# GNN kernel: one shared buffer for both layers' sums with split zeroing, fused aggregate bias, and reordered engine schedules

A Trainium2 kernel in raw Bass, reviewed for correctness before it was run.

## The reference

~~~python
import numpy as np
import jax
import jax.numpy as jnp
def _softmax(x, axis=-1):
    return jax.nn.softmax(x, axis=axis)
def _gelu(x):
    return jax.nn.gelu(x, approximate=True)
def _silu(x):
    return jax.nn.silu(x)
def _sigmoid(x):
    return jax.nn.sigmoid(x)
def _layernorm(x, axis=-1, eps=1e-05):
    m = jnp.mean(x, axis=axis, keepdims=True)
    v = jnp.var(x, axis=axis, keepdims=True)
    return (x - m) / jnp.sqrt(v + eps)
def _scatter_add(tgt, idx, src, axis=0):
    return tgt.at[idx].add(src)
def _segment_sum(src, seg, n):
    return jax.ops.segment_sum(src, seg, n)
kernel_name = 'mk_gnn_preln_d2_gnn_r8_861c34'
def setup_inputs(seed: int=0):
    np.random.seed(seed)
    _w = jnp.asarray
    def _rec_inputs():
        import jax
        import jax.numpy as jnp
        _gk = jax.random.key(seed)
        x = -0.000202 + 1 * jax.random.normal(jax.random.fold_in(_gk, 1), (6250, 128), jnp.float32)
        _s = jax.random.randint(jax.random.fold_in(_gk, 2), (100000,), 0, 6250, jnp.int32)
        _d = jax.random.randint(jax.random.fold_in(_gk, 3), (100000,), 0, 6250, jnp.int32)
        _loop = jnp.arange(6250, dtype=jnp.int32)
        src = jnp.concatenate([_s, _d, _loop])
        dst = jnp.concatenate([_d, _s, _loop])
        _o = jnp.argsort(dst, stable=True)
        src = src[_o]
        dst = dst[_o]
        edge_attr_64 = -8.4373e-05 + 1.00001 * jax.random.normal(jax.random.fold_in(_gk, 12), (206250, 64), jnp.float32)
        return (x, src, dst, edge_attr_64)
    x, src, dst, edge_attr_64 = _rec_inputs()
    def _L0_gnn_setup():
        import jax, jax.numpy as jnp
        import numpy as np
        N_NODES = 6250
        N_EDGES = 100000
        D = 128
        key = jax.random.key(seed)
        kx, ke, kw = jax.random.split(key, 3)
        x = jax.random.normal(kx, (N_NODES, D), dtype=jnp.float32)
        edge_index = jax.random.randint(ke, (2, N_EDGES), 0, N_NODES, dtype=jnp.int64)
        W = jax.random.normal(kw, (D, D), dtype=jnp.float32) / np.sqrt(D)
        return {'x': x, 'edge_index': edge_index, 'W': W}
    _L0_gnn_all = _L0_gnn_setup()
    _L0_gnn_in = {k: v for k, v in _L0_gnn_all.items() if k in ('W',)}
    del _L0_gnn_all
    def _L1_gnn_setup():
        import jax, jax.numpy as jnp
        import numpy as np
        N_NODES = 6250
        N_EDGES = 100000
        NODE_DIM = 128
        EDGE_DIM = 64
        HID = 256
        LN_EPS = 1e-05
        key = jax.random.key(seed)
        ks = jax.random.split(key, 16)
        def lin(k, fan_in, fan_out):
            bound = 1.0 / np.sqrt(fan_in)
            kw, kb = jax.random.split(k)
            W = jax.random.uniform(kw, (fan_in, fan_out), jnp.float32, -bound, bound)
            b = jax.random.uniform(kb, (fan_out,), jnp.float32, -bound, bound)
            return (W, b)
        W1, b1 = lin(ks[0], 2 * NODE_DIM + EDGE_DIM, HID)
        W2, b2 = lin(ks[1], HID, NODE_DIM)
        U1, b3 = lin(ks[2], 2 * NODE_DIM, HID)
        U2, b4 = lin(ks[3], HID, NODE_DIM)
        return {'node_features': jax.random.normal(ks[4], (N_NODES, NODE_DIM), jnp.float32), 'edge_features': jax.random.normal(ks[5], (N_EDGES, EDGE_DIM), jnp.float32), 'W1': W1, 'b1': b1, 'W2': W2, 'b2': b2, 'U1': U1, 'b3': b3, 'U2': U2, 'b4': b4, 'gamma': jnp.ones((NODE_DIM,), jnp.float32), 'beta': jnp.zeros((NODE_DIM,), jnp.float32), 'src': jax.random.randint(ks[6], (N_EDGES,), 0, N_NODES), 'dst': jax.random.randint(ks[7], (N_EDGES,), 0, N_NODES)}
    _L1_gnn_all = _L1_gnn_setup()
    _L1_gnn_in = {k: v for k, v in _L1_gnn_all.items() if k in ('W1', 'b1', 'W2', 'b2', 'U1', 'b3', 'U2', 'b4', 'gamma', 'beta')}
    del _L1_gnn_all
    return {'x': x, 'src': src, 'dst': dst, 'edge_attr_64': edge_attr_64, 'L0_gnn_W': _L0_gnn_in['W'], 'L1_gnn_W1': _L1_gnn_in['W1'], 'L1_gnn_b1': _L1_gnn_in['b1'], 'L1_gnn_W2': _L1_gnn_in['W2'], 'L1_gnn_b2': _L1_gnn_in['b2'], 'L1_gnn_U1': _L1_gnn_in['U1'], 'L1_gnn_b3': _L1_gnn_in['b3'], 'L1_gnn_U2': _L1_gnn_in['U2'], 'L1_gnn_b4': _L1_gnn_in['b4'], 'L1_gnn_gamma': _L1_gnn_in['gamma'], 'L1_gnn_beta': _L1_gnn_in['beta']}
def reference(x, src, dst, edge_attr_64, L0_gnn_W, L1_gnn_W1, L1_gnn_b1, L1_gnn_W2, L1_gnn_b2, L1_gnn_U1, L1_gnn_b3, L1_gnn_U2, L1_gnn_b4, L1_gnn_gamma, L1_gnn_beta):
    import jax
    import jax.numpy as jnp
    def _L0_gnn_ref(x, edge_index, W):
        import jax, jax.numpy as jnp
        import numpy as np
        N_NODES = 6250
        N_EDGES = 100000
        D = 128
        N = x.shape[0]
        loops = jnp.arange(N, dtype=edge_index.dtype)
        row = jnp.concatenate([edge_index[0], loops])
        col = jnp.concatenate([edge_index[1], loops])
        h = x @ W
        deg = jax.ops.segment_sum(jnp.ones_like(col, dtype=x.dtype), col, num_segments=N)
        deg_inv_sqrt = jnp.where(deg > 0, jax.lax.rsqrt(jnp.maximum(deg, 1.0)), 0.0)
        norm = deg_inv_sqrt[row] * deg_inv_sqrt[col]
        msgs = norm[:, None] * h[row]
        out = jax.ops.segment_sum(msgs, col, num_segments=N)
        return jnp.tanh(out) + x
    def _L1_gnn_ref(node_features, edge_features, W1, b1, W2, b2, U1, b3, U2, b4, gamma, beta, src, dst):
        import jax, jax.numpy as jnp
        import numpy as np
        N_NODES = 6250
        N_EDGES = 100000
        NODE_DIM = 128
        EDGE_DIM = 64
        HID = 256
        LN_EPS = 1e-05
        N = node_features.shape[0]
        msg_in = jnp.concatenate([node_features[src], node_features[dst], edge_features], axis=-1)
        m = jax.nn.gelu(msg_in @ W1 + b1, approximate=False) @ W2 + b2
        msum = jax.ops.segment_sum(m, dst, num_segments=N)
        cnt = jax.ops.segment_sum(jnp.ones((m.shape[0],), m.dtype), dst, num_segments=N)
        agg = msum / jnp.maximum(cnt, 1.0)[:, None]
        comb = jnp.concatenate([node_features, agg], axis=-1)
        upd = jax.nn.gelu(comb @ U1 + b3, approximate=False) @ U2 + b4
        x = upd + node_features
        mu = jnp.mean(x, axis=-1, keepdims=True)
        var = jnp.mean(jnp.square(x - mu), axis=-1, keepdims=True)
        return (x - mu) / jnp.sqrt(var + LN_EPS) * gamma + beta
    edge_index = jnp.stack([src, dst])
    h = jnp.maximum(_layernorm(x, axis=-1), 0.0)
    x = x + _L0_gnn_ref(h, edge_index, L0_gnn_W)
    h = jnp.maximum(_layernorm(x, axis=-1), 0.0)
    x = x + _L1_gnn_ref(h, edge_attr_64, L1_gnn_W1, L1_gnn_b1, L1_gnn_W2, L1_gnn_b2, L1_gnn_U1, L1_gnn_b3, L1_gnn_U2, L1_gnn_b4, L1_gnn_gamma, L1_gnn_beta, src, dst)
    return x
_drawn_inputs = setup_inputs
def setup_inputs(seed=0):
    import zlib
    import numpy as np
    out = dict(_drawn_inputs(seed))
    spreads = {'L1_gnn_gamma': (1.0, 0.2), 'L1_gnn_beta': (0.0, 0.1)}
    factors = {'edge_attr_64': 8.0,
     'L1_gnn_W1': 7.545,
     'L1_gnn_b1': 42.659,
     'L1_gnn_W2': 6.707,
     'L1_gnn_b2': 64.0,
     'L1_gnn_b3': 32.894,
     'L1_gnn_b4': 8.0}
    for name, (base, spread) in spreads.items():
        noise = np.random.default_rng([zlib.crc32(name.encode()), seed]).standard_normal(out[name].shape)
        drawn = base * np.exp(spread * noise) if base else spread * noise
        out[name] = jnp.asarray(drawn.astype(out[name].dtype))
    for name, factor in factors.items():
        out[name] = (out[name] * factor).astype(out[name].dtype)
    return out
~~~

## The kernel before

This version passed the check below.

Parts that the change does not touch are left out, as marked.

~~~python
from contextlib import ExitStack
import concourse.bass as bass
import numpy as np
from concourse import mybir
F32 = mybir.dt.float32
F32R = mybir.dt.float32r
BF16 = mybir.dt.bfloat16
I32 = mybir.dt.int32
I16 = mybir.dt.int16
ALU = mybir.AluOpType
ACT = mybir.ActivationFunctionType
AX = mybir.AxisListType
P = 128
N = 6250
E = 206250
D = 128
ED = 64
H = 256
EPS = 1e-5
BLOCKS = -(-N // P)
NPAD = BLOCKS * P
TW = 2
TILE = TW * P
TILES = -(-E // TILE)
GROWS = TILES * TW
U = 8
HALF = U // 2
REAL = TILES + BLOCKS - 1
ITERS = -(-REAL // U)
CHUNKS = -(-ITERS * U // P)
SPAD = CHUNKS * P
SLOTS = U * TW
RING = 4
LAG = 2
LCOLS = -(-GROWS // P)
GB = 7
GROUPS = BLOCKS // GB
assert GROUPS * GB == BLOCKS
UB = 4
UNITS = -(-BLOCKS // UB)
LAST = BLOCKS - (UNITS - 1) * UB
# ... lines 42 to 54 left out
def gnn_program(nc, x, step_src_dst, dst_rows, row_last, tile_last, ef_t, W, W1, b1, W2, b2, U1, b3,
                U2, b4, gamma, beta, out):
    y_dram = nc.dram_tensor("y_table", [NPAD, D], F32).ap()
    a_dram = nc.dram_tensor("a_table", [NPAD, H], F32).ap()
    rel_dram = nc.dram_tensor("rel_rows", [SPAD, TILE], BF16).ap()
    x1_dram = nc.dram_tensor("x1_spill", [P, BLOCKS * D], F32).ap()
    h2b_dram = nc.dram_tensor("h2b_spill", [P, BLOCKS * D], F32).ap()
    degree_dram = nc.dram_tensor("degree_spill", [2, NPAD], F32).ap()
    h2t_dram = nc.dram_tensor("h2t_spill", [P, NPAD], F32).ap()
    ctx = ExitStack()
    def sem(name):
        return ctx.enter_context(nc.semaphore(name))
    def place(stack, name, shape, dt):
        return stack.enter_context(nc.sbuf_tensor(name, shape, dt))
    def blocks_table(engine, row, first, count, most):
        _, values = nc.values_load_multi_w_load_instructions(
            row[0:1, bass.ds(first, count)], engines=[engine.engine], min_val=0, max_val=most,
            skip_runtime_bounds_check_because="clamped where it is written")
        return values
    with ctx:
# ... lines 75 to 121 left out
            srcf = place(area, "srcf", [P, CHUNKS, TILE], F32)
        with ExitStack() as area:
            w2_sb = place(area, "w2_sb", [P, 2, D], F32)
            u1_sb = place(area, "u1_sb", [P, 2, H], F32)
            u2_sb = place(area, "u2_sb", [P, 2, D], F32)
            deg_in = [place(area, f"deg_in{i}", [P, 2, UB * P], F32) for i in range(2)]
            h2b_in = [place(area, f"h2b_in{i}", [P, UB, D], F32) for i in range(2)]
            h2t_in = [place(area, f"h2t_in{i}", [P, UB * P], F32) for i in range(2)]
            x1_in = [place(area, f"x1_in{i}", [P, UB, D], F32) for i in range(2)]
            bias2 = [place(area, f"bias2{i}", [P, UB * P], F32) for i in range(2)]
            aggt = [place(area, f"aggt{i}", [P, UB * P], F32) for i in range(2)]
            hidt = [place(area, f"hidt{i}", [P, 2, UB, P], F32) for i in range(2)]
            zz = [place(area, f"zz{i}", [P, UB, D], F32) for i in range(2)]
            zsq = place(area, "zsq", [P, UB, D], F32)
            zn = [place(area, f"zn{i}", [P, UB, D], F32) for i in range(2)]
            out_sb = [place(area, f"out_sb{i}", [P, UB, D], F32) for i in range(2)]
            zmean = place(area, "zmean", [P, BLOCKS], F32)
            zvar = place(area, "zvar", [P, BLOCKS], F32)
            zrstd = place(area, "zrstd", [P, BLOCKS], F32)
        bhl = place(ctx, "bhl", [P, BLOCKS, 2, H], F32R)
        with ExitStack() as area:
            xh = place(area, "xh", [P, BLOCKS, D], F32)
            sum0 = place(area, "sum0", [P, BLOCKS, D], F32)
        sum1 = place(ctx, "sum1", [P, BLOCKS, 2, P], F32)
        with ExitStack() as area:
            relf = place(area, "relf", [P, CHUNKS, TILE], F32)
            relb_rows = place(area, "relb_rows", [P, CHUNKS, TILE], BF16)
        with ExitStack() as area:
            onehot_0 = [place(area, f"onehot_0{i}", [P, HALF * TW, P], F32) for i in range(2)]
            g0 = place(area, "g0", [P, SLOTS, D], F32)
        with ExitStack() as area:
            w_sb = place(area, "w_sb", [P, D], F32)
            w1ab = place(area, "w1ab", [P, 2, H], F32)
# ... lines 155 to 175 left out
        bank = [ctx.enter_context(nc.psum_tensor(f"bank{i}", [P, 512], F32)) for i in range(8)]
        def width(n):
            return UB if n < UNITS - 1 else LAST
        def of(n):
            return slice(n * UB, n * UB + width(n))
        def nodes(n):
# ... lines 182 to 184 left out
        def setup():
# ... lines 186 to 208 left out
            with nc.Block() as block:
                @block.sync
                def _(sp):
                    sp.dma_start(last_c[:], row_last).then_inc(row_last_in, 16)
                    sp.dma_start(last_i[:], tile_last.to_broadcast([P, TILES])).then_inc(tile_last_in, 16)
                    for g in range(GROUPS):
                        sp.dma_start(xh[:, group(g)], x[g * GB * P:(g + 1) * GB * P, :].rearrange("(b p) f -> p b f", p=P)).then_inc(x_in[g], 16)
                    sp.wait_ge(relf_ready, 2)
                    sp.dma_start(rel_dram.rearrange("(k p) e -> p k e", p=P), relb_rows[:]).then_inc(rel_stored, 16)
                    for g in range(GROUPS):
                        sp.wait_ge(y_ready, g + 1)
                        sp.dma_start(y_dram[g * GB * P:(g + 1) * GB * P, :].rearrange("(b p) f -> p b f", p=P),
                                     sum0[:, group(g), :]).then_inc(y_stored, 16)
                    sp.wait_ge(degree_out, 1)
                    sp.dma_start(degree_dram.rearrange("k (b p) -> (k b) p", p=P), degree_rows[0:2 * BLOCKS]).then_inc(degree_stored, 16)
# ... lines 224 to 247 left out
                def _(act):
                    for b in range(BLOCKS):
                        if b % GB == 0:
                            act.wait_ge(x_in[b // GB], 16)
                        last = nc.scalar.activation(sum0[:, b, :], xh[:, b, :], ACT.Copy, accum_out=mean[:, b:b + 1])
                    last.then_inc(x_stats, 1)
                    act.wait_ge(x_mean, 1)
                    for b in range(BLOCKS):
                        last = nc.scalar.activation(sum0[:, b, :], xh[:, b, :], ACT.Square, bias=mean[:, b:b + 1],
                                                    accum_out=rstd[:, b:b + 1])
                    last.then_inc(x_var, 1)
                    act.wait_ge(x_var, 1)
                    nc.scalar.activation(rstd[:], rstd[:], ACT.Sqrt, bias=eps_t[:], scale=1.0 / D).then_inc(x_std, 1)
                    def tables(groups):
                        for n in groups:
# ... lines 263 to 278 left out
                def _(dve):
# ... lines 280 to 292 left out
                    nc.vector.tensor_tensor(hi_below[:], per_block(hi_c[:], BLOCKS), per_column(iota_n[:, 0:BLOCKS], LCOLS),
                                            ALU.is_lt).then_inc(below_ready, 1)
                    nc.vector.tensor_scalar(ident[:], iota_n[:], iota_p[:], None, ALU.is_equal).then_inc(constants, 1)
                    dve.wait_ge(tile_last_in, 16)
                    nc.vector.tensor_copy(lastf[:, 0:TILES], last_i[:])
# ... lines 298 to 301 left out
                    dve.wait_ge(iotas, 5)
                    nc.vector.tensor_scalar(stair[:], iota_s[:], small[:, 2:3], None, ALU.is_gt).then_inc(stair_ready, 1)
                    dve.wait_ge(below_sum, 1)
                    nc.vector.tensor_copy(row_idx[:], bank[5][:, 0:BLOCKS]).then_inc(row_known, 1)
# ... lines 306 to 313 left out
                    dve.sem_inc(steps_known, 1)
                    nc.vector.tensor_scalar(shift[:], iota_n[:], 1.0, iota_p[:], ALU.add, ALU.is_equal)
                    nc.vector.tensor_scalar(wrap[:], iota_n[:], float(1 - P), iota_p[:], ALU.add, ALU.is_equal).then_inc(constants, 1)
                    for k in range(row_banks):
                        w = min(512, SPAD - 512 * k)
                        at = slice(512 * k, 512 * k + w)
                        link(nc.vector.tensor_scalar(c_row[:, at], bank[k][0:1, 0:w], float(BLOCKS - 1), None, ALU.min))
                        link(nc.vector.tensor_tensor(lastf[32:33, 0:w], iota_s[32:33, at], bank[k][32:33, 0:w], ALU.subtract))
                        link(nc.vector.tensor_scalar(t_row[:, at], lastf[32:33, 0:w], float(TILES - 1), 0.0, ALU.min, ALU.max))
                    dve.wait_ge(steps_in, 16 * CHUNKS)
                    nc.vector.tensor_copy(srcf[:], step_i[:, :, 0, :]).then_inc(srcf_ready, 1)
                    nc.vector.tensor_tensor(relf[:], step_i[:, :, 1, :], per_block(c_col[:], TILE), ALU.add).then_inc(relf_ready, 1)
                    dve.wait_ge(relf_ready, 1)
                    nc.vector.tensor_copy(relb_rows[:], relf[:]).then_inc(relf_ready, 1)
                    def search(g):
                        dve.wait_ge(row_dst_in[g], 16 * GB)
                        link(nc.vector.tensor_tensor(before[:, group(g)], row_dst[:, group(g)], per_block(node[:, group(g)], P), ALU.is_lt))
                        nc.vector.tensor_reduce(inrow[:, group(g)], before[:, group(g)], AX.X, ALU.add).then_inc(searched, 1)
                    dve.wait_ge(x_stats, 1)
                    nc.vector.tensor_scalar(mean[:], mean[:], -1.0 / D, None, ALU.mult).then_inc(x_mean, 1)
                    for g in range(GROUPS - 4):
                        search(g)
                    dve.wait_ge(x_std, 1)
                    link(nc.vector.reciprocal(rstd[:], rstd[:]))
                    nc.vector.tensor_tensor(mean[:], mean[:], rstd[:], ALU.mult).then_inc(x_rstd, 1)
                    for g in range(GROUPS - 4, GROUPS - 1):
                        search(g)
                    dve.wait_ge(x_norm, 1)
                    nc.vector.tensor_tensor(xh[:], xh[:], sum0[:], ALU.add)
                    search(GROUPS - 1)
                    dve.wait_ge(searched, GROUPS)
                    nc.vector.scalar_tensor_tensor(first[:, 0:BLOCKS], rowf[:], float(P), inrow[:], ALU.mult, ALU.add).then_inc(first_ready, 1)
                    dve.wait_ge(next_ready, 1)
                    link(nc.vector.tensor_tensor(count[:], bank[6][:, 0:BLOCKS], first[:, 0:BLOCKS], ALU.subtract))
                    nc.vector.tensor_scalar(dis[:], count[:], 1.0, 1.0, ALU.add, ALU.max).then_inc(deg_ready, 1)
                    link(nc.vector.tensor_scalar(degree[:, 0], count[:], 1.0, None, ALU.max))
                    link(nc.vector.reciprocal(degree[:, 0], degree[:, 0]))
                    nc.vector.tensor_scalar(degree[:, 1], count[:], 1.0, None, ALU.min).then_inc(degree_ready, 1)
                    dve.wait_ge(deg_root, 1)
                    link(nc.vector.reciprocal(dis[:], dis[:]))
                    for g in range(GROUPS):
                        nc.vector.tensor_tensor(sum0[:, group(g)], sum0[:, group(g)], per_block(dis[:, group(g)], D), ALU.mult).then_inc(y_ready, 1)
                @block.tensor
                def _(pe):
# ... lines 358 to 386 left out
        def layer0():
# ... lines 388 to 391 left out
            with nc.Block() as block:
                @block.gpsimd
                def _(pool):
                    gathers(pool, g0, y_dram, idx_ready, scattered, begun)
                @block.scalar
# ... lines 397 to 453 left out
        def middle():
# ... lines 455 to 477 left out
            with nc.Block() as block:
# ... lines 479 to 503 left out
                @block.gpsimd
                def _(pool):
                    def scale(n):
                        if n >= 2:
                            pool.wait_ge(turned, n - 1)
                        nc.gpsimd.tensor_tensor(t0[n % 2][:, 0:width(n)], sum0[:, of(n)], per_block(dis[:, of(n)], D),
                                                ALU.mult).then_inc(scaled, 1)
                    def residuals(n):
                        pool.wait_ge(normed, n + 1)
                        pool.wait_ge(weights, 80)
                        nc.gpsimd.tensor_tensor(xh[:, of(n)], xh[:, of(n)], per_column(beta_bc[:], width(n)), ALU.add).then_inc(x1b_ready, 1)
                        if n >= 2:
                            pool.wait_ge(h2b_stored[n % 2], stores(n - 2))
                        nc.gpsimd.tensor_tensor(h2b[n % 2][:, 0:width(n)], h2[n % 2][:, 0:width(n)],
                                                per_column(b4_bc[:], width(n)), ALU.add).then_inc(h2b_ready, 1)
                    def invert(n):
                        pool.wait_ge(var_ready, n + 1)
                        nc.gpsimd.tensor_tensor(rstd[:, of(n)], rstd[:, of(n)], power[:, 0:width(n)], ALU.pow).then_inc(rstd_ready, 1)
                        pool.wait_ge(rstd_ready, n + 1)
                        nc.gpsimd.tensor_tensor(mean[:, of(n)], mean[:, of(n)], rstd[:, of(n)], ALU.mult).then_inc(shift_ready, 1)
                    pipeline((scale, -1), (residuals, 2), (invert, 1))
                @block.scalar
                def _(act):
# ... lines 527 to 531 left out
                    def turn_out(n):
# ... lines 533 to 535 left out
                        nc.scalar.copy(flat(t0t[:, 0:width(n)]), bank[0][:, 0:width(n) * P]).then_inc(turned_out, 1)
                    def squares(n):
                        act.wait_ge(mean_ready, n + 1)
                        if n >= 1:
                            act.wait_ge(squares_ready, n)
                        for k in range(width(n)):
                            b = n * UB + k
                            last = nc.scalar.activation(squared[:, k, :], xh[:, b, :], ACT.Square, bias=mean[:, b:b + 1],
                                                        accum_out=rstd[:, b:b + 1])
                        last.then_inc(squares_ready, 1)
                    def split_b(n):
                        for m, blocks in pairs(n):
                            act.wait_ge(b_made, m + 1)
                            nc.scalar.copy(bhl[:, n * UB + blocks.start:n * UB + blocks.stop, 0, :], pair_of(b_bank(m), blocks)).then_inc(b_high, 1)
                    def turn_h2_out(n):
# ... lines 551 to 554 left out
                        nc.scalar.copy(flat(h2t[n % 2][:, 0:width(n)]), bank[1][:, 0:width(n) * P]).then_inc(h2t_ready, 1)
                    def norm(n):
                        act.wait_ge(shift_ready, n + 1)
                        if n >= 2:
# ... lines 559 to 566 left out
                @block.vector
                def _(dve):
                    link = Chain(dve, dve_done)
                    def residual(n):
                        dve.wait_ge(tanhed, n + 1)
                        nc.vector.tensor_tensor(xh[:, of(n)], xh[:, of(n)], t1[n % 2][:, 0:width(n)], ALU.add).then_inc(x1_ready, 1)
                        dve.wait_ge(x1_ready, n + 1)
                        link(nc.vector.tensor_reduce(mean[:, of(n)], xh[:, of(n)], AX.X, ALU.add))
                        nc.vector.tensor_scalar(mean[:, of(n)], mean[:, of(n)], -1.0 / D, None, ALU.mult).then_inc(mean_ready, 1)
                    def take_a(n, which):
                        for m, blocks in pairs(n)[which]:
                            dve.wait_ge(a_made, m + 1)
                            if n >= 2:
                                dve.wait_ge(a_stored[n % 2], stores(n - 2))
                            nc.vector.tensor_tensor(a_out[n % 2][:, blocks], pair_of(a_bank(m), blocks),
                                                    per_column(b1_bc[:], blocks.stop - blocks.start), ALU.add).then_inc(a_ready, 1)
                    def variance(n):
                        dve.wait_ge(squares_ready, n + 1)
                        nc.vector.tensor_scalar(rstd[:, of(n)], rstd[:, of(n)], 1.0 / D, EPS, ALU.mult, ALU.add).then_inc(var_ready, 1)
                    def b_rest(n):
                        for m, blocks in pairs(n):
                            at = slice(n * UB + blocks.start, n * UB + blocks.stop)
                            dve.wait_ge(b_high, m + 1)
                            nc.vector.tensor_tensor(bhl[:, at, 1, :], pair_of(b_bank(m), blocks), bhl[:, at, 0, :],
                                                    ALU.subtract).then_inc(b_low, 1)
                    dve.wait_ge(weights, 80)
                    pipeline((residual, 1), (lambda n: take_a(n, slice(0, 1)), 3), (variance, 1),
                             (lambda n: take_a(n, slice(1, 2)), 3), (b_rest, 3))
                @block.tensor
                def _(pe):
                    def turn(source, to, n, done):
                        for k in range(width(n)):
                            last = nc.tensor.transpose(bank[to][:, k * P:(k + 1) * P], source[n % 2][:, k, :], ident[:])
                        last.then_inc(done, 1)
                    def turn_sums(n):
                        pe.wait_ge(scaled, n + 1)
                        if n >= 1:
                            pe.wait_ge(turned_out, n)
# ... lines 605 to 632 left out
        def layer1():
# ... lines 634 to 649 left out
            with nc.Block() as block:
                @block.sync
                def _(sp):
                    rel_flat = rel_dram.rearrange("(o s) e -> o (s e)", o=1)
                    def load(h, step):
                        sp.dma_start(relb[h][:].rearrange("p s e -> p (s e)"),
                                     rel_flat[:, bass.ds(step * TILE, HALF * TILE)].to_broadcast([P, HALF * TILE])).then_inc(rel_loaded[h], 16)
                        t = blocks_table(sp, t_row, step, HALF, TILES - 1)
                        for j in range(HALF):
                            for part in (slice(0, ED), low):
                                sp.dma_start(ef[h][part, j, :], ef_t[bass.ds(t[j], 1)].rearrange("o k e -> (o k) e")).then_inc(ef_loaded[h], 16)
                    for part in (slice(0, ED), low):
                        sp.dma_start(w1c[part, :], W1[2 * D:2 * D + ED, :]).then_inc(w1c_in, 16)
                    for h in range(2):
                        load(h, h * HALF)
                    sp.dma_start(b3_col[:], b3).then_inc(update_weights, 16)
                    sp.dma_start(b2_col[:], b2).then_inc(update_weights, 16)
                    sp.dma_start(gam_bc[:], gamma.to_broadcast([P, D])).then_inc(update_weights, 16)
                    with sp.Fori(0, ITERS - 1) as i:
# ... lines 669 to 672 left out
                @block.gpsimd
                def _(pool):
                    gathers(pool, g1, a_dram, idx_ready, scattered, begun)
                @block.scalar
# ... lines 677 to 697 left out
                def _(dve):
                    dve.sem_inc(added, RING)
                    dve.sem_inc(accumulated, RING)
                    def onehots_t(h, loads):
                        dve.wait_ge(rel_loaded[h], 16 * loads)
                        nc.vector.tensor_scalar(onehot_t[h][:], relb[h][:], iota_p[:], None, ALU.is_equal).then_inc(onehot_t_ready, 1)
                    def split_ef(h, halves):
                        dve.wait_ge(ef_high, halves)
                        nc.vector.tensor_tensor(ef_hl[h][low], ef[h][low], ef_hl[h][low], ALU.subtract).then_inc(ef_split, 1)
                    def add(i, u):
                        s = TW * (u % U)
                        for j in range(s, s + TW):
                            dve.wait_ge(gathered[j], 16 * i + (before + 16 * (u // U + 1)))
                        dve.wait_ge(pre_ready, U * i + (u + 1))
                        g = flat(g1[:, s:s + TW, :])
                        nc.vector.tensor_tensor(g, g, pre_bank[u % RING][:], ALU.add).then_inc(added, 1)
                    def body(i, last):
                        for h in range(2):
                            more = not (last and h == 1)
                            c = blocks_table(dve, c_row, U * i + h * HALF, HALF, BLOCKS - 1)
                            for j in range(HALF):
                                u = h * HALF + j
                                dve.wait_ge(scattered, U * i + (U + u + 1))
                                dve.wait_ge(accumulated, U * i + (RING + u))
                                blk = sum1[:, bass.ds(c[j], 1)].rearrange("p o a n -> p o (a n)")
                                nc.vector.tensor_tensor(blk, blk, sum_bank[u % RING][:, 0:H].unsqueeze(1), ALU.add).then_inc(accumulated, 1)
                                if not (last and u + LAG >= U):
                                    add(i, u + LAG)
                                if more and j == 0:
                                    onehots_t(1 - h, i + (1 + h))
                                    split_ef(1 - h, 2 * i + (h + 2))
                                if more and j == 1:
                                    onehots(onehot_1[1 - h], U * i + (h + 1) * HALF, onehot_ready)
                    dve.wait_ge(w1c_high, 1)
                    nc.vector.tensor_tensor(w1c_hl[:, 1, :], w1c[:], w1c_hl[:, 0, :], ALU.subtract).then_inc(w1c_ready, 1)
                    onehots_t(0, 1)
                    split_ef(0, 1)
                    onehots(onehot_1[0], 0, onehot_ready)
                    nc.vector.memset(sum1[:], 0.0).then_inc(zeroed, 1)
                    for u in range(LAG):
                        add(0, u)
                    dve.wait_ge(zeroed, 1)
                    with dve.Fori(0, ITERS - 1) as i:
                        body(i, False)
                    body(ITERS - 1, True)
                @block.tensor
                def _(pe):
                    pe.sem_inc(scattered, U)
                    pe.wait_ge(w1c_ready, 1)
                    def pre(i, u, c):
                        pe.wait_ge(added, U * i + (u + 1))
# ... lines 749 to 779 left out
                                pre(i, u + LAG, c[u % HALF])
                    c = blocks_table(pe, c_row, 0, LAG, BLOCKS - 1)
                    for u in range(LAG):
                        pre(0, u, c[u])
                    with pe.Fori(0, ITERS - 1) as i:
                        body(i, False)
                    body(ITERS - 1, True)
        def update():
            weights = sem("up_weights")
            (means, bias_ready, agg_made, agg_ready, hid_ready, hid_out, upd_ready, z_ready, zmean_ready, squares_ready, var_ready,
             rstd_ready, shift_ready, normed, gained, out_ready, dve_done) = (
                sem("up_" + k) for k in ("means", "bias_ready", "agg_made", "agg_ready", "hid_ready", "hid_out", "upd_ready", "z_ready",
                                         "zmean_ready", "squares_ready", "var_ready", "rstd_ready", "shift_ready", "normed",
                                         "gained", "out_ready", "dve_done"))
            deg_loaded, h2t_loaded, h2b_loaded, x1_loaded, stored = (
                [sem(f"up_{k}{i}") for i in range(2)] for k in ("deg_loaded", "h2t_loaded", "h2b_loaded", "x1_loaded", "stored"))
            def transfers(n):
                return 16 * (n // 2 + 1)
            def pipeline(*stages):
                for i in range(-3, UNITS + 3):
                    for stage, lag in stages:
                        if 0 <= i - lag < UNITS:
                            stage(i - lag)
            with nc.Block() as block:
                @block.sync
                def _(sp):
# ... lines 806 to 808 left out
                    def load_degrees(n):
                        if n >= 2:
                            sp.wait_ge(agg_ready, n - 1)
                        sp.dma_start(deg_in[n % 2][:, :, 0:width(n) * P],
                                     degree_dram[:, nodes(n)].rearrange("(o k) n -> o k n", o=1).to_broadcast([P, 2, width(n) * P])).then_inc(deg_loaded[n % 2], 16)
                    def load_h2t(n):
                        if n >= 2:
                            sp.wait_ge(hid_ready, 2 * (n - 1))
                        sp.dma_start(h2t_in[n % 2][:, 0:width(n) * P], h2t_dram[:, nodes(n)]).then_inc(h2t_loaded[n % 2], 16)
                    def load_rows(n):
                        if n >= 2:
                            sp.wait_ge(z_ready, n - 1)
                        sp.dma_start(flat(h2b_in[n % 2][:, 0:width(n)]), h2b_dram[:, nodes(n)]).then_inc(h2b_loaded[n % 2], 16)
                        if n >= 2:
# ... lines 823 to 831 left out
                        if full < width(n):
                            rows = N - N // P * P
                            sp.dma_start(out[N - rows:N, :], out_sb[n % 2][0:rows, full, :]).then_inc(stored[n % 2], 16)
                    assert LAST == 1
                    pipeline((load_degrees, -2), (load_h2t, -2), (load_rows, -1), (store, 2))
                    for n in (UNITS - 2, UNITS - 1):
                        sp.wait_ge(stored[n % 2], transfers(n))
                @block.gpsimd
                def _(pool):
                    def bias(n):
                        pool.wait_ge(deg_loaded[n % 2], transfers(n))
                        if n >= 2:
                            pool.wait_ge(agg_ready, n - 1)
                        at = slice(0, width(n) * P)
                        nc.gpsimd.tensor_scalar(bias2[n % 2][:, at], deg_in[n % 2][:, 1, at], b2_col[:], None, ALU.mult).then_inc(bias_ready, 1)
                    def invert(n):
                        pool.wait_ge(var_ready, n + 1)
                        nc.gpsimd.tensor_tensor(zrstd[:, of(n)], zvar[:, of(n)], power[:, 0:width(n)], ALU.pow).then_inc(rstd_ready, 1)
                        pool.wait_ge(rstd_ready, n + 1)
                        nc.gpsimd.tensor_tensor(zmean[:, of(n)], zmean[:, of(n)], zrstd[:, of(n)], ALU.mult).then_inc(shift_ready, 1)
                    def finish(n):
                        pool.wait_ge(gained, n + 1)
                        pool.wait_ge(x1_loaded[n % 2], transfers(n))
                        if n >= 2:
                            pool.wait_ge(stored[n % 2], transfers(n - 2))
                        nc.gpsimd.tensor_tensor(out_sb[n % 2][:, 0:width(n)], zn[n % 2][:, 0:width(n)], x1_in[n % 2][:, 0:width(n)],
                                                ALU.add).then_inc(out_ready, 1)
                    pipeline((bias, -1), (invert, 1), (finish, 1))
                @block.vector
                def _(dve):
                    link = Chain(dve, dve_done)
                    def aggregate(n):
                        at = slice(0, width(n) * P)
                        if n >= 2:
                            dve.wait_ge(hid_ready, 2 * (n - 1))
                        dve.wait_ge(deg_loaded[n % 2], transfers(n))
                        dve.wait_ge(agg_made, n + 1)
                        nc.vector.tensor_tensor(aggt[n % 2][:, at], bank[n % 2][:, at], deg_in[n % 2][:, 0, at], ALU.mult).then_inc(means, 1)
                        dve.wait_ge(means, n + 1)
                        dve.wait_ge(bias_ready, n + 1)
                        nc.vector.tensor_tensor(aggt[n % 2][:, at], aggt[n % 2][:, at], bias2[n % 2][:, at], ALU.add).then_inc(agg_ready, 1)
                    def residual(n):
                        w = width(n)
                        dve.wait_ge(upd_ready, n + 1)
                        dve.wait_ge(h2b_loaded[n % 2], transfers(n))
                        if n >= 2:
                            dve.wait_ge(normed, n - 1)
                        nc.vector.tensor_tensor(flat(zz[n % 2][:, 0:w]), bank[6 + n % 2][:, 0:w * D], flat(h2b_in[n % 2][:, 0:w]),
                                                ALU.add).then_inc(z_ready, 1)
                        dve.wait_ge(z_ready, n + 1)
                        link(nc.vector.tensor_reduce(zmean[:, of(n)], zz[n % 2][:, 0:w], AX.X, ALU.add))
                        nc.vector.tensor_scalar(zmean[:, of(n)], zmean[:, of(n)], -1.0 / D, None, ALU.mult).then_inc(zmean_ready, 1)
                    def variance(n):
                        dve.wait_ge(squares_ready, n + 1)
                        nc.vector.tensor_scalar(zvar[:, of(n)], zvar[:, of(n)], 1.0 / D, EPS, ALU.mult, ALU.add).then_inc(var_ready, 1)
                    def gain(n):
                        dve.wait_ge(normed, n + 1)
                        zs = zn[n % 2][:, 0:width(n)]
                        nc.vector.tensor_tensor(zs, zs, per_column(gam_bc[:], width(n)), ALU.mult).then_inc(gained, 1)
                    pipeline((residual, 1), (variance, 1), (aggregate, -1), (gain, 1))
                @block.scalar
                def _(act):
                    def gelu(n):
                        w = width(n)
                        if n >= 2:
                            act.wait_ge(upd_ready, n - 1)
                        for a in range(2):
                            act.wait_ge(hid_ready, 2 * n + a + 1)
                            last = nc.scalar.activation(flat(hidt[n % 2][:, a, 0:w]), bank[2 + 2 * a + n % 2][:, 0:w * P], ACT.Gelu, bias=b3_col[:, a:a + 1])
                        last.then_inc(hid_out, 1)
                    def squares(n):
                        act.wait_ge(zmean_ready, n + 1)
                        if n >= 1:
                            act.wait_ge(squares_ready, n)
                        for k in range(width(n)):
                            b = n * UB + k
                            last = nc.scalar.activation(zsq[:, k, :], zz[n % 2][:, k, :], ACT.Square, bias=zmean[:, b:b + 1],
                                                        accum_out=zvar[:, b:b + 1])
                        last.then_inc(squares_ready, 1)
                    def norm(n):
                        act.wait_ge(shift_ready, n + 1)
                        if n >= 2:
                            act.wait_ge(out_ready, n - 1)
                        for k in range(width(n)):
                            b = n * UB + k
                            last = nc.scalar.activation(zn[n % 2][:, k, :], zz[n % 2][:, k, :], ACT.Identity, bias=zmean[:, b:b + 1],
                                                        scale=zrstd[:, b:b + 1])
                        last.then_inc(normed, 1)
                    pipeline((squares, 1), (norm, 1), (gelu, 0))
                @block.tensor
                def _(pe):
                    def by_w2(n):
                        if n >= 2:
                            pe.wait_ge(agg_ready, n - 1)
                        for a in range(2):
                            last = nc.tensor.matmul(bank[n % 2][:, 0:width(n) * P], w2_sb[:, a, :], sum1[:, of(n), a, :], start=a == 0, stop=a == 1)
                        last.then_inc(agg_made, 1)
                    def by_u1(n):
                        pe.wait_ge(h2t_loaded[n % 2], transfers(n))
                        if n >= 2:
                            pe.wait_ge(hid_out, n - 1)
                        at = slice(0, width(n) * P)
                        for a in range(2):
                            to = bank[2 + 2 * a + n % 2][:, at]
                            nc.tensor.matmul(to, u1_sb[:, 0, a * P:(a + 1) * P], h2t_in[n % 2][:, at], start=True, stop=False)
                            if a == 0:
                                pe.wait_ge(agg_ready, n + 1)
                            nc.tensor.matmul(to, u1_sb[:, 1, a * P:(a + 1) * P], aggt[n % 2][:, at], start=False, stop=True).then_inc(hid_ready, 1)
                    def by_u2(n):
                        pe.wait_ge(hid_out, n + 1)
                        if n >= 2:
                            pe.wait_ge(z_ready, n - 1)
                        for k in range(width(n)):
                            for a in range(2):
                                last = nc.tensor.matmul(bank[6 + n % 2][:, k * D:(k + 1) * D], hidt[n % 2][:, a, k, :], u2_sb[:, a, :], start=a == 0, stop=a == 1)
                        last.then_inc(upd_ready, 1)
                    pe.wait_ge(weights, 48)
                    pipeline((by_w2, -1), (by_u2, 1), (by_u1, 0))
# ... lines 950 to 954 left out
def kernel(**inputs):
# ... lines 956 to 991 left out
    aps = {n: nc.dram_tensor("in_" + n, a.shape, mybir.dt.from_np(a.dtype), kind="ExternalInput").ap()
           for n, a in arrays.items()}
    out = nc.dram_tensor("out", (N, D), F32, kind="ExternalOutput").ap()
# ... lines 995 to 998 left out
~~~

## The change

The change makes `xh`, `sum0` and `sum1` explicit views of one SBUF tensor, `sums`. The second half of layer 1's accumulator can then be cleared unit by unit in the middle phase, leaving only the `xh` half to clear at the start of layer 1. In the update phase the GpSimd bias product and its buffer disappear into one Vector `scalar_tensor_tensor`, and the stages of Vector, Scalar and GpSimd are reordered so that each waits less on the others. The mean scaling in setup moves earlier, and layer 1 loads all eight block indices of an iteration at once.

~~~diff
--- before.py
+++ after.py
@@ -127,9 +127,8 @@
             deg_in = [place(area, f"deg_in{i}", [P, 2, UB * P], F32) for i in range(2)]
             h2b_in = [place(area, f"h2b_in{i}", [P, UB, D], F32) for i in range(2)]
             h2t_in = [place(area, f"h2t_in{i}", [P, UB * P], F32) for i in range(2)]
             x1_in = [place(area, f"x1_in{i}", [P, UB, D], F32) for i in range(2)]
-            bias2 = [place(area, f"bias2{i}", [P, UB * P], F32) for i in range(2)]
             aggt = [place(area, f"aggt{i}", [P, UB * P], F32) for i in range(2)]
             hidt = [place(area, f"hidt{i}", [P, 2, UB, P], F32) for i in range(2)]
             zz = [place(area, f"zz{i}", [P, UB, D], F32) for i in range(2)]
             zsq = place(area, "zsq", [P, UB, D], F32)
@@ -138,12 +137,12 @@
             zmean = place(area, "zmean", [P, BLOCKS], F32)
             zvar = place(area, "zvar", [P, BLOCKS], F32)
             zrstd = place(area, "zrstd", [P, BLOCKS], F32)
         bhl = place(ctx, "bhl", [P, BLOCKS, 2, H], F32R)
-        with ExitStack() as area:
-            xh = place(area, "xh", [P, BLOCKS, D], F32)
-            sum0 = place(area, "sum0", [P, BLOCKS, D], F32)
-        sum1 = place(ctx, "sum1", [P, BLOCKS, 2, P], F32)
+        sums = place(ctx, "sums", [P, 2 * BLOCKS * D], F32)
+        xh = sums[:, 0:BLOCKS * D].rearrange("p (b f) -> p b f", f=D)
+        sum0 = sums[:, BLOCKS * D:].rearrange("p (b f) -> p b f", f=D)
+        sum1 = sums[:].rearrange("p (b a n) -> p b a n", a=2, n=P)
         with ExitStack() as area:
             relf = place(area, "relf", [P, CHUNKS, TILE], F32)
             relb_rows = place(area, "relb_rows", [P, CHUNKS, TILE], BF16)
         with ExitStack() as area:
@@ -319,8 +318,10 @@
                         at = slice(512 * k, 512 * k + w)
                         link(nc.vector.tensor_scalar(c_row[:, at], bank[k][0:1, 0:w], float(BLOCKS - 1), None, ALU.min))
                         link(nc.vector.tensor_tensor(lastf[32:33, 0:w], iota_s[32:33, at], bank[k][32:33, 0:w], ALU.subtract))
                         link(nc.vector.tensor_scalar(t_row[:, at], lastf[32:33, 0:w], float(TILES - 1), 0.0, ALU.min, ALU.max))
+                    dve.wait_ge(x_stats, 1)
+                    nc.vector.tensor_scalar(mean[:], mean[:], -1.0 / D, None, ALU.mult).then_inc(x_mean, 1)
                     dve.wait_ge(steps_in, 16 * CHUNKS)
                     nc.vector.tensor_copy(srcf[:], step_i[:, :, 0, :]).then_inc(srcf_ready, 1)
                     nc.vector.tensor_tensor(relf[:], step_i[:, :, 1, :], per_block(c_col[:], TILE), ALU.add).then_inc(relf_ready, 1)
                     dve.wait_ge(relf_ready, 1)
@@ -328,10 +329,8 @@
                     def search(g):
                         dve.wait_ge(row_dst_in[g], 16 * GB)
                         link(nc.vector.tensor_tensor(before[:, group(g)], row_dst[:, group(g)], per_block(node[:, group(g)], P), ALU.is_lt))
                         nc.vector.tensor_reduce(inrow[:, group(g)], before[:, group(g)], AX.X, ALU.add).then_inc(searched, 1)
-                    dve.wait_ge(x_stats, 1)
-                    nc.vector.tensor_scalar(mean[:], mean[:], -1.0 / D, None, ALU.mult).then_inc(x_mean, 1)
                     for g in range(GROUPS - 4):
                         search(g)
                     dve.wait_ge(x_std, 1)
                     link(nc.vector.reciprocal(rstd[:], rstd[:]))
@@ -572,8 +571,11 @@
                         nc.vector.tensor_tensor(xh[:, of(n)], xh[:, of(n)], t1[n % 2][:, 0:width(n)], ALU.add).then_inc(x1_ready, 1)
                         dve.wait_ge(x1_ready, n + 1)
                         link(nc.vector.tensor_reduce(mean[:, of(n)], xh[:, of(n)], AX.X, ALU.add))
                         nc.vector.tensor_scalar(mean[:, of(n)], mean[:, of(n)], -1.0 / D, None, ALU.mult).then_inc(mean_ready, 1)
+                    def zero(n):
+                        dve.wait_ge(scaled, n + 1)
+                        nc.vector.memset(sum0[:, of(n)], 0.0)
                     def take_a(n, which):
                         for m, blocks in pairs(n)[which]:
                             dve.wait_ge(a_made, m + 1)
                             if n >= 2:
@@ -589,9 +591,9 @@
                             dve.wait_ge(b_high, m + 1)
                             nc.vector.tensor_tensor(bhl[:, at, 1, :], pair_of(b_bank(m), blocks), bhl[:, at, 0, :],
                                                     ALU.subtract).then_inc(b_low, 1)
                     dve.wait_ge(weights, 80)
-                    pipeline((residual, 1), (lambda n: take_a(n, slice(0, 1)), 3), (variance, 1),
+                    pipeline((zero, 0), (residual, 1), (lambda n: take_a(n, slice(0, 1)), 3), (variance, 1),
                              (lambda n: take_a(n, slice(1, 2)), 3), (b_rest, 3))
                 @block.tensor
                 def _(pe):
                     def turn(source, to, n, done):
@@ -711,33 +713,33 @@
                         dve.wait_ge(pre_ready, U * i + (u + 1))
                         g = flat(g1[:, s:s + TW, :])
                         nc.vector.tensor_tensor(g, g, pre_bank[u % RING][:], ALU.add).then_inc(added, 1)
                     def body(i, last):
+                        c = blocks_table(dve, c_row, U * i, U, BLOCKS - 1)
                         for h in range(2):
                             more = not (last and h == 1)
-                            c = blocks_table(dve, c_row, U * i + h * HALF, HALF, BLOCKS - 1)
                             for j in range(HALF):
                                 u = h * HALF + j
                                 dve.wait_ge(scattered, U * i + (U + u + 1))
                                 dve.wait_ge(accumulated, U * i + (RING + u))
-                                blk = sum1[:, bass.ds(c[j], 1)].rearrange("p o a n -> p o (a n)")
+                                blk = sum1[:, bass.ds(c[u], 1)].rearrange("p o a n -> p o (a n)")
                                 nc.vector.tensor_tensor(blk, blk, sum_bank[u % RING][:, 0:H].unsqueeze(1), ALU.add).then_inc(accumulated, 1)
                                 if not (last and u + LAG >= U):
                                     add(i, u + LAG)
                                 if more and j == 0:
                                     onehots_t(1 - h, i + (1 + h))
                                     split_ef(1 - h, 2 * i + (h + 2))
                                 if more and j == 1:
                                     onehots(onehot_1[1 - h], U * i + (h + 1) * HALF, onehot_ready)
+                    nc.vector.memset(xh[:], 0.0).then_inc(zeroed, 1)
+                    dve.wait_ge(zeroed, 1)
                     dve.wait_ge(w1c_high, 1)
                     nc.vector.tensor_tensor(w1c_hl[:, 1, :], w1c[:], w1c_hl[:, 0, :], ALU.subtract).then_inc(w1c_ready, 1)
                     onehots_t(0, 1)
                     split_ef(0, 1)
                     onehots(onehot_1[0], 0, onehot_ready)
-                    nc.vector.memset(sum1[:], 0.0).then_inc(zeroed, 1)
                     for u in range(LAG):
                         add(0, u)
-                    dve.wait_ge(zeroed, 1)
                     with dve.Fori(0, ITERS - 1) as i:
                         body(i, False)
                     body(ITERS - 1, True)
                 @block.tensor
@@ -785,11 +787,11 @@
                         body(i, False)
                     body(ITERS - 1, True)
         def update():
             weights = sem("up_weights")
-            (means, bias_ready, agg_made, agg_ready, hid_ready, hid_out, upd_ready, z_ready, zmean_ready, squares_ready, var_ready,
+            (means, agg_made, agg_ready, hid_ready, hid_out, upd_ready, z_ready, zmean_ready, squares_ready, var_ready,
              rstd_ready, shift_ready, normed, gained, out_ready, dve_done) = (
-                sem("up_" + k) for k in ("means", "bias_ready", "agg_made", "agg_ready", "hid_ready", "hid_out", "upd_ready", "z_ready",
+                sem("up_" + k) for k in ("means", "agg_made", "agg_ready", "hid_ready", "hid_out", "upd_ready", "z_ready",
                                          "zmean_ready", "squares_ready", "var_ready", "rstd_ready", "shift_ready", "normed",
                                          "gained", "out_ready", "dve_done"))
             deg_loaded, h2t_loaded, h2b_loaded, x1_loaded, stored = (
                 [sem(f"up_{k}{i}") for i in range(2)] for k in ("deg_loaded", "h2t_loaded", "h2b_loaded", "x1_loaded", "stored"))
@@ -837,14 +839,8 @@
                     for n in (UNITS - 2, UNITS - 1):
                         sp.wait_ge(stored[n % 2], transfers(n))
                 @block.gpsimd
                 def _(pool):
-                    def bias(n):
-                        pool.wait_ge(deg_loaded[n % 2], transfers(n))
-                        if n >= 2:
-                            pool.wait_ge(agg_ready, n - 1)
-                        at = slice(0, width(n) * P)
-                        nc.gpsimd.tensor_scalar(bias2[n % 2][:, at], deg_in[n % 2][:, 1, at], b2_col[:], None, ALU.mult).then_inc(bias_ready, 1)
                     def invert(n):
                         pool.wait_ge(var_ready, n + 1)
                         nc.gpsimd.tensor_tensor(zrstd[:, of(n)], zvar[:, of(n)], power[:, 0:width(n)], ALU.pow).then_inc(rstd_ready, 1)
                         pool.wait_ge(rstd_ready, n + 1)
@@ -855,9 +851,9 @@
                         if n >= 2:
                             pool.wait_ge(stored[n % 2], transfers(n - 2))
                         nc.gpsimd.tensor_tensor(out_sb[n % 2][:, 0:width(n)], zn[n % 2][:, 0:width(n)], x1_in[n % 2][:, 0:width(n)],
                                                 ALU.add).then_inc(out_ready, 1)
-                    pipeline((bias, -1), (invert, 1), (finish, 1))
+                    pipeline((finish, 2), (invert, 1))
                 @block.vector
                 def _(dve):
                     link = Chain(dve, dve_done)
                     def aggregate(n):
@@ -867,10 +863,10 @@
                         dve.wait_ge(deg_loaded[n % 2], transfers(n))
                         dve.wait_ge(agg_made, n + 1)
                         nc.vector.tensor_tensor(aggt[n % 2][:, at], bank[n % 2][:, at], deg_in[n % 2][:, 0, at], ALU.mult).then_inc(means, 1)
                         dve.wait_ge(means, n + 1)
-                        dve.wait_ge(bias_ready, n + 1)
-                        nc.vector.tensor_tensor(aggt[n % 2][:, at], aggt[n % 2][:, at], bias2[n % 2][:, at], ALU.add).then_inc(agg_ready, 1)
+                        nc.vector.scalar_tensor_tensor(aggt[n % 2][:, at], deg_in[n % 2][:, 1, at], b2_col[:], aggt[n % 2][:, at],
+                                                       ALU.mult, ALU.add).then_inc(agg_ready, 1)
                     def residual(n):
                         w = width(n)
                         dve.wait_ge(upd_ready, n + 1)
                         dve.wait_ge(h2b_loaded[n % 2], transfers(n))
@@ -887,9 +883,9 @@
                     def gain(n):
                         dve.wait_ge(normed, n + 1)
                         zs = zn[n % 2][:, 0:width(n)]
                         nc.vector.tensor_tensor(zs, zs, per_column(gam_bc[:], width(n)), ALU.mult).then_inc(gained, 1)
-                    pipeline((residual, 1), (variance, 1), (aggregate, -1), (gain, 1))
+                    pipeline((aggregate, -1), (gain, 2), (residual, 1), (variance, 1))
                 @block.scalar
                 def _(act):
                     def gelu(n):
                         w = width(n)
@@ -916,9 +912,9 @@
                             b = n * UB + k
                             last = nc.scalar.activation(zn[n % 2][:, k, :], zz[n % 2][:, k, :], ACT.Identity, bias=zmean[:, b:b + 1],
                                                         scale=zrstd[:, b:b + 1])
                         last.then_inc(normed, 1)
-                    pipeline((squares, 1), (norm, 1), (gelu, 0))
+                    pipeline((squares, 1), (gelu, 0), (norm, 1))
                 @block.tensor
                 def _(pe):
                     def by_w2(n):
                         if n >= 2:
~~~

## The check

The check is the build for the chip, then a run in the instruction-level simulator with its race detector on. The run must end, and the outputs must be finite and agree with the reference within bounds. The ways it can end:

A. it passes
B. a data race: two accesses to the same memory (SBUF, PSUM or DRAM) that nothing orders, a PSUM bank conflict among them
C. a semaphore race: a wait that different increments can meet, or an increment or clear that is not ordered with a wait and can change what the wait sees
D. deadlock or hang: instructions wait on each other for ever, whether the build finds the cycle, the simulator stops, or the run times out
E. NaN or inf turns up in an output or on the way
F. wrong values: finite, but they differ from the reference by more than the check allows
G. a read of memory that was never written or still holds another tile's data, or an access out of bounds
H. the build refuses the kernel: no space, an operand or instruction that the hardware rules do not allow, or a check of the builder such as low-precision accumulation
I. the chip stops the program with an error

## The review, before the run

**Shared buffer.** `sums` has 2·49·128 = 12544 columns. `xh` takes columns 0–6271, `sum0` takes 6272–12543, and `sum1` as (49, 2, 128) covers all of them. The old code already laid `sum1` over the freed `xh` and `sum0`, so addresses and lifetimes stay the same. Dim 0 still steps one whole row. The three names are now access patterns instead of handles. Partial and dynamic indexing of a pattern already occurs in `ef_t[bass.ds(t[j], 1)]`.

**Zeroing.** `zero(n)` waits `scaled >= n + 1`. The Pool `scale(n)` raises that on completion and is the only visible reader of `sum0` in the middle phase. Units 0–12 cover blocks 0–48. The memset has no increment of its own, but the block end already has to order Vector writes. Layer 1's last `accumulated` increment has no visible wait before `by_w2` reads `sum1`. The `xh` half is cleared and waited on through `zeroed` before any accumulate. It relies on the middle phase having finished its x1 stores. The old memset of `sum1` needed the same, and no x1-store wait precedes it in the visible layer 1 code.

**Deadlock in the middle phase.** `zero(i)` needs `scale(i)`, which Pool reaches after its step i-2, that is, after `residuals(i-4)` and `invert(i-3)`. By then Vector has finished step i-1. There `take_a(i-4)` already required the normed rows of i-4, `variance(i-3)` is done, and `residual(i-2)` implies `turned >= i-1`. No cycle.

**Setup move.** `x_stats` comes from Scalar's first loop, which waits only on `x_in`. Sync issues those loads before any wait, so the earlier Vector wait cannot close a cycle.

**Update schedule, the riskiest part.**
- Sync step i runs `load_degrees(i+2)`, `load_h2t(i+2)`, `load_rows(i+1)`, `store(i-2)`.
- The x1 half of `load_rows(i+1)` should wait for `finish(i-1)`, now in Pool step i+1. That needs `gain(i-1)`, in Vector step i+1 behind `aggregate(i+2)`.
- `aggregate(i+2)` needs the degrees load that Sync issued first in step i, `by_w2(i+2)` and `by_u1(i)`. None of them needs the blocked `load_rows(i+1)`.
- Scalar step i runs `squares(i-1)`, `gelu(i)`, `norm(i-1)`. `gelu(i)` needs `by_u1(i)`, whose `aggregate(i)` ran in Vector step i-1. `norm(i-1)` needs `invert(i-1)` in Pool step i, behind `finish(i-2)`, whose gain is in Vector step i.
- The step range ends at 15, and lag 2 of unit 12 falls at 14, so nothing is dropped.

**Buffer reuse in update.**
- `deg_in`: `load_degrees(n)` waits `agg_ready >= n-1`. The fused instruction that reads row 1 now raises `agg_ready`, so both reads are covered.
- `aggt`: the read after write is held by `dve.wait_ge(means, n + 1)`. Reuse waits `hid_ready >= 2(n-1)`.
- `zn`: `norm(n)` waits `out_ready >= n-1`, and `finish` follows `gained`, so the later gain is covered.
- `zz`: `residual(n)` waits `normed >= n-1`.
- PSUM banks 0–7 keep their old guards.
- The parity DMA semaphores keep one load in flight each.
- `b2_col`: the old Pool user waited on no weight semaphore beyond `deg_loaded`. The Vector user waits on `deg_loaded` too, so the ordering is inherited.

**Operands and numerics.** The argument order matches the earlier `scalar_tensor_tensor(first...)`. It computes `deg_in[1]·b2 + aggt`, the same arithmetic as before. All operands start at partition 0. `bias_ready` is gone from both name lists and from every visible user.

**Index table.** `blocks_table(dve, c_row, U * i, U, BLOCKS - 1)` reads the same entries, and `c[u]` matches. Eight values are live at once instead of four, although the total loaded per body is still eight. Register pressure is the one build risk here.

Least trust goes to the update schedule, with its unseen x1 wait and store lines, and then to the unseen end of the middle phase.

Chances: A 87%, B 4%, C 1%, D 3%, E 0.5%, F 1.5%, G 1%, H 2%, I 0%.

Forecast: A

## The result

The version passed the check.

## An earlier try

An earlier version of this change read memory that it had not written, or went out of bounds:

~~~text
RuntimeError: Attempt to read data for sbuf tensor sum1 (id: 80) accessed memory that's potentially conflicting with
  - xh (line 68, 
~~~

From that version to this one:

~~~diff
--- before.py
+++ after.py
@@ -132,22 +132,22 @@
             hidt = [place(area, f"hidt{i}", [P, 2, UB, P], F32) for i in range(2)]
             zz = [place(area, f"zz{i}", [P, UB, D], F32) for i in range(2)]
             zsq = place(area, "zsq", [P, UB, D], F32)
             zn = [place(area, f"zn{i}", [P, UB, D], F32) for i in range(2)]
             out_sb = [place(area, f"out_sb{i}", [P, UB, D], F32) for i in range(2)]
             zmean = place(area, "zmean", [P, BLOCKS], F32)
             zvar = place(area, "zvar", [P, BLOCKS], F32)
             zrstd = place(area, "zrstd", [P, BLOCKS], F32)
         bhl = place(ctx, "bhl", [P, BLOCKS, 2, H], F32R)
-        with ExitStack() as area:
-            xh = place(area, "xh", [P, BLOCKS, D], F32)
-            sum0 = place(area, "sum0", [P, BLOCKS, D], F32)
-        sum1 = place(ctx, "sum1", [P, BLOCKS, 2, P], F32)
+        sums = place(ctx, "sums", [P, 2 * BLOCKS * D], F32)
+        xh = sums[:, 0:BLOCKS * D].rearrange("p (b f) -> p b f", f=D)
+        sum0 = sums[:, BLOCKS * D:].rearrange("p (b f) -> p b f", f=D)
+        sum1 = sums[:].rearrange("p (b a n) -> p b a n", a=2, n=P)
         with ExitStack() as area:
             relf = place(area, "relf", [P, CHUNKS, TILE], F32)
             relb_rows = place(area, "relb_rows", [P, CHUNKS, TILE], BF16)
         with ExitStack() as area:
             onehot_0 = [place(area, f"onehot_0{i}", [P, HALF * TW, P], F32) for i in range(2)]
             g0 = place(area, "g0", [P, SLOTS, D], F32)
         with ExitStack() as area:
             w_sb = place(area, "w_sb", [P, D], F32)
             w1ab = place(area, "w1ab", [P, 2, H], F32)
~~~

## Which parts matter

Each of these was run through the same check:

- the change without its part at lines 731 to 739 (from `dve.wait_ge(w1c_high, 1)`) of the kernel before: passed the check

## Why

**One tensor, three views.** The decisive place is `sums`. An earlier try differed from the passing version only there. It kept `xh`, `sum0` and `sum1` as separate tensors, with `sum1` over the bytes of the other two, and the simulator stopped with "Attempt to read data for sbuf tensor sum1 (id: 80) accessed memory that's potentially conflicting with - xh".

The kernel before also laid `sum1` over the other two, but `nc.vector.memset(sum1[:], 0.0)` rewrote every byte under the name `sum1` before anything read it. The change clears through the other names, `sum0[:, of(n)]` and `xh[:]`. With separate tensors, the first accumulate then reads as `sum1` bytes last written as another tensor. As views of `sums`, the clear and the read belong to one tensor. The printed message is cut off, so it does not show whether `sum0` was listed too.

**Coverage of the clear.** `sums` has 2·49·128 = 12544 columns. `xh` is columns 0–6271, `sum0` is 6272–12543, and one block of `sum1` is 256 columns. Since 6272 / 256 = 24.5, block 24 lies half in each view, so an accumulate into it needs both clears, and the block index is known only at run time. `zero(n)` covers units 0–12, that is blocks 0–48, in the middle phase. `nc.vector.memset(xh[:], 0.0)` and `dve.wait_ge(zeroed, 1)` then stand at the head of the layer 1 Vector code. A partial range would leave old sums in the accumulator (not run).

**Clearing after the last read.** In the middle phase Pool's `scale(n)` reads `sum0[:, of(n)]` and raises `scaled`. `zero(n)` waits with `dve.wait_ge(scaled, n + 1)`. Without that wait, Vector could clear a unit that Pool has not read (not run).

**The moved clear.** The change without its part at lines 731 to 739 also passed. If that part is taken as both the new `xh` clear and the removal of the old one, the variant clears all of `sum1` as before. The new position is then not needed for correctness. That run does not test whether `zero` covers its half, because a full clear makes it redundant.

**Fused bias.** `scalar_tensor_tensor` computes `deg_in[1]·b2 + aggt`, as the two old instructions did. It follows `dve.wait_ge(means, n + 1)`, which orders the read of `aggt` behind the multiply. It raises `agg_ready`, on which `load_degrees` waits before refilling `deg_in`, so both rows are guarded.

**Update schedule.** On Vector and Pool the new order works because the lags moved with it. On Vector, `gain` now stands before `residual` and `variance`, with lag 2. At lag 1, `gain(n)` would come before `variance(n)` in the same step. `gain(n)` would wait for `normed`, which needs `shift_ready`, `rstd_ready` and `var_ready` from that later `variance(n)`, so Vector would wait on itself (not run).

Pool has the same shape. `finish` stands before `invert` with lag 2. At lag 1, `finish(n)` would wait for `gained`, which needs the later `invert(n)` (not run). The steps run to 15, and unit 12 at lag 2 falls on step 14, so no unit is dropped.

**Not settled.** The lines that end the Sync code of the middle phase and the x1 wait in `load_rows` are left out. The pass shows that the race detector accepts them, not which line gives the order. No run isolates the fused bias, the schedule changes or the setup move, and none shows a speed.

## On a chip

The memsets in `zero(n)` carry no increment of their own, but before the first accumulate Vector waits on `zeroed`, which its later memset of `xh` raises. The Trainium skill's page "VectorE: DVE Perf Modes" reports stale data on trn2 when a Vector instruction reads what the one directly before it wrote, with no semaphore between them; one Vector instruction in between removed it there. Other Vector instructions stand between these memsets and the first accumulate, so that measured case does not apply directly, but this order is still one to confirm on a chip. Nothing shown was run on one.

## The review in hindsight

The forecast was right. The steps that decided it were the Pool `scaled` count against `zero(n)`, the guards on `deg_in` and `aggt`, and the walk through the update phase step by step. That walk gave the right unit for each engine and found no cycle in the lines it could see; the x1 wait was not among them.

There is one real gap. The review says of the shared buffer that "addresses and lifetimes stay the same" and passes on, as if the views were only a new spelling. It did not ask which name last wrote the bytes that `sum1` reads. The diff answers that: it deletes `nc.vector.memset(sum1[:], 0.0)`, the write through `sum1` that preceded its reads, and clears through `xh` and `sum0` instead. With the old separate tensors this is exactly what stopped the earlier try. So the merge into `sums` is what makes the split clear legal, and G deserved a worked argument rather than a bare 1%.

## What to carry to other kernels

When a change clears or fills a buffer through one name and reads it through another, check that both names are views of one tensor. Equal addresses are not enough, since the simulator refuses most reads of SBUF bytes last written as a different tensor. When a full clear is deleted, ask what else it did: here it also handed the bytes over to the accumulator's own name.
